# A change to a kernel

A Trainium2 kernel in raw Bass. Each change is traced through the code before it is run; then its result is given, and at the end why.

## The inputs

From the reference program:

~~~python
kernel_name = 'mk_metaformer_d1_conv_nchw512_r4_369be5'
_drawn_inputs = setup_inputs
def setup_inputs(seed: int=0):
    np.random.seed(seed)
    _w = jnp.asarray
    def _rec_inputs():
        import jax
        import jax.numpy as jnp
        _gk = jax.random.key(seed)
        x = -0.000125 + 0.9999 * jax.random.normal(jax.random.fold_in(_gk, 1), (16, 128, 16, 16), jnp.float32)
        return x
    x = _rec_inputs()
    def _L0_conv_setup():
        import jax, jax.numpy as jnp
        import numpy as np
        EPS = 1e-08
        def _compute_W(V, C, eps=EPS):
            W = jnp.eye(C, dtype=V.dtype)
            def step(W, v):
                v = v / (jnp.linalg.norm(v) + eps)
                W = W - 2.0 * jnp.outer(v, v @ W)
                return (W, None)
            W, _ = jax.lax.scan(step, W, V)
            return W
        key = jax.random.key(seed)
        k1, k2 = jax.random.split(key)
        x = jax.random.normal(k1, (16, 128, 16, 16), dtype=jnp.float32)
        V = jax.random.normal(k2, (32, 128), dtype=jnp.float32)
        return {'x': x, 'V': V}
    _L0_conv_all = _L0_conv_setup()
    _L0_conv_in = {k: v for k, v in _L0_conv_all.items() if k in ('V',)}
    del _L0_conv_all
    def _L0_ffn_setup():
        import jax, jax.numpy as jnp
        import numpy as np
        NUM_EXPERTS = 32
        GROUP_SIZE = 4
        NUM_GROUPS = NUM_EXPERTS // GROUP_SIZE
        C_CAP = 1.0
        key = jax.random.key(seed)
        ks = jax.random.split(key, 5)
        B, S, H = (16, 512, 128)
        D_FF = int(H * 4 * (2.0 / 3.0))
        x = jax.random.normal(ks[0], (B, S, H), dtype=jnp.float32)
        W_router = jax.random.normal(ks[1], (H, NUM_EXPERTS), dtype=jnp.float32) * (1.0 / np.sqrt(H))
        b_router = jnp.zeros((NUM_EXPERTS,), dtype=jnp.float32)
        W_up = jax.random.normal(ks[2], (NUM_GROUPS, H, D_FF), dtype=jnp.float32) * (1.0 / np.sqrt(H))
        b_up = jnp.zeros((NUM_GROUPS, D_FF), dtype=jnp.float32)
        W_down = jax.random.normal(ks[3], (NUM_EXPERTS, D_FF, H), dtype=jnp.float32) * (1.0 / np.sqrt(D_FF))
        b_down = jnp.zeros((NUM_EXPERTS, H), dtype=jnp.float32)
        return {'x': x, 'W_router': W_router, 'b_router': b_router, 'W_up': W_up, 'b_up': b_up, 'W_down': W_down, 'b_down': b_down}
    _L0_ffn_all = _L0_ffn_setup()
    _L0_ffn_in = {k: v for k, v in _L0_ffn_all.items() if k in ('W_router', 'b_router', 'W_up', 'b_up', 'W_down', 'b_down')}
    del _L0_ffn_all
    return {'x': x, 'L0_conv_V': _L0_conv_in['V'], 'L0_ffn_W_router': _L0_ffn_in['W_router'], 'L0_ffn_b_router': _L0_ffn_in['b_router'], 'L0_ffn_W_up': _L0_ffn_in['W_up'], 'L0_ffn_b_up': _L0_ffn_in['b_up'], 'L0_ffn_W_down': _L0_ffn_in['W_down'], 'L0_ffn_b_down': _L0_ffn_in['b_down']}
def setup_inputs(seed=0):
    import zlib
    import numpy as np
    out = dict(_drawn_inputs(seed))
    spreads = {'L0_ffn_b_router': (0.0, 0.8), 'L0_ffn_b_up': (0.0, 0.8), 'L0_ffn_b_down': (0.0, 0.765)}
    factors = {}
    for name, (base, spread) in spreads.items():
        noise = np.random.default_rng([zlib.crc32(name.encode()), seed]).standard_normal(out[name].shape)
        drawn = base * np.exp(spread * noise) if base else spread * noise
        out[name] = jnp.asarray(drawn.astype(out[name].dtype))
    for name, factor in factors.items():
        out[name] = (out[name] * factor).astype(out[name].dtype)
    return out
~~~

## The kernel

This version passes the check below. Parts that the changes do not touch are left out, as marked.

~~~python
import numpy as np
from contextlib import ExitStack
import concourse.bass as bass
from concourse import mybir
IMAGES, C, SIDE = 16, 128, 16
PIX = SIDE * SIDE
TOK = IMAGES * PIX
E = 32
K = TOK // E
GROUPS = 8
PER = E // GROUPS
DFF = 341
HH = 32
P = 128
CH = TOK // 512
TPC = 4
TILES = TOK // P
ROW = C + E
FF = [(0, 128), (128, 128), (256, DFF - 256)]
FR = DFF - 256
LEVELS = 5
FLOOR = 2.0 ** -102
LOW_EXP, EXP_ROUNDS, MAN_ROUNDS = -16, 4, 7
ROUNDS = EXP_ROUNDS + MAN_ROUNDS
FULL_EXP_ROUNDS, FULL_MAN_ROUNDS = 7, 23
QUARTERS = P // E
CANDS = 8 * QUARTERS
# ... lines 28 to 39 left out
CH16_COLS = 4 * P
DVE_KEYS = 544
LEAD, CLOSING = 16, 0.8
AHEAD = 16
ACT_KEYS = CH * P - DVE_KEYS
def constants():
    i = np.arange(P)
    a = np.zeros((P, C32_COLS), np.float32)
    a[:, slice(*C32["ident"])] = np.eye(P)
    a[:, slice(*C32["centre"])] = np.eye(P) - 1.0 / P
    a[:HH, slice(*C32["two_eye"])] = 2 * np.eye(HH)
    r = np.arange(HH)
    for l in range(LEVELS):
        m = (r[:, None] >> (l + 1) == r[None, :] >> (l + 1)) & ((r[:, None] >> l & 1) == 0) & ((r[None, :] >> l & 1) == 1)
        a[:HH, C32["merge"][0] + l * HH:C32["merge"][0] + (l + 1) * HH] = m.T
        if l == 0:
            a[:HH, slice(*C32["merge0"])] = m
    a[:, C32["tile_start"][0]] = (i % TILES) * P
    a[:, C32["slot_col"][0]] = i
    b = np.zeros((P, C16_COLS), np.float32)
    b[:, slice(*C16["ident"])] = np.eye(P)
    b[:, slice(*C16["tri"])] = i[:, None] <= i[None, :]
    b[:, slice(*C16["slots"])] = i[None, :]
    h = np.zeros((P, CH16_COLS), np.float16)
    u, e = i // E, i % E
    h[:, 0:P] = e[:, None] == e[None, :]
    h[:, P:2 * P] = (e[:, None] == e[None, :]) & (u[:, None] < u[None, :])
    q, t = i // TILES, i % TILES
    h[:, 2 * P:3 * P] = (q[:, None] == q[None, :]) & (t[:, None] < t[None, :])
    h[:, 3 * P:] = -0.5 * (e[:, None] == e[None, :])
    return a, b.astype(np.float16), h
def metaformer_block(nc, x, V, w_router, b_router, w_up, b_up, w_down, b_down, c32, c16, ch16, out):
    f32, f16, i32 = mybir.dt.float32, mybir.dt.float16, mybir.dt.int32
    ALU, ACT, AX = mybir.AluOpType, mybir.ActivationFunctionType, mybir.AxisListType
    rows = nc.dram_tensor("token_rows", (TOK, ROW), f32, kind="Internal").ap()
    acc = [nc.dram_tensor(f"acc{i}", (TOK, C), f32, kind="Internal").ap() for i in range(2)]
    ctx = ExitStack()
    with ctx:
        def sb(name, shape, dt=f32):
            return ctx.enter_context(nc.sbuf_tensor(name, shape, dt))
        def pb(name, shape, dt=f32):
            return ctx.enter_context(nc.psum_tensor(name, shape, dt))
        def sem(name):
            return ctx.enter_context(nc.semaphore(name))
# ... lines 84 to 86 left out
        def c_(name, n=P):
            return k32[0:n, slice(*C32[name])]
# ... lines 89 to 96 left out
        X = sb("X", [P, CH, 512])
# ... lines 98 to 101 left out
        v_t = sb("v_t", [P, HH])
        v_c = sb("v_c", [HH, C])
        gm = sb("gm", [HH, LEVELS, HH])
# ... lines 105 to 108 left out
        v_vb = sb("v_vb", [HH, C + E])
        t_vb = sb("t_vb", [HH, C + E])
        cb = sb("cb", [P, C + E])
        warm = sb("warm", [1, 2])
        router = sb("router", [P, E])
        router_b = sb("router_b", [P, E])
        stage_w = sb("stage_w", [P, C + 2 * E])
        bn1 = sb("bn1", [P, CH, TPC, 6])
        mv1 = sb("mv1", [P, CH, TPC, 2])
        ve1 = sb("ve1", [P, CH, TPC])
        rs1 = sb("rs1", [P, CH, TPC])
        bn2 = sb("bn2", [P, CH, TPC, 6])
        mv2 = sb("mv2", [P, CH, TPC, 2])
        ve2 = sb("ve2", [P, CH, TPC])
        rs2 = sb("rs2", [P, CH, TPC])
        nb2 = sb("nb2", [P, CH, TPC])
        mhalf = sb("mhalf", [P, TPC])
        x1 = sb("x1", [P, TILES, C])
        xf = sb("xf", [P, TILES, C])
        mx = sb("mx", [P, CH, TPC])
        sm = sb("sm", [P, CH, TPC])
        rsm = sb("rsm", [P, CH, TPC])
        S = sb("S", [P, TILES, E])
# ... lines 132 to 166 left out
        after = sb("after", [P, GROUPS, P], f16)
# ... lines 168 to 181 left out
        xT = xg[:, :, :].rearrange("p e c -> p (e c)")[:, 0:TOK].rearrange("p (g u c) -> p g u c", g=CH, u=TPC)
        lg = act[:, 0, :, :].rearrange("p j n -> p (j n)")[:, 0:CH * P].rearrange("p (g u e) -> p g u e", g=CH, u=TPC)
        pr = act[:, 1, :, :].rearrange("p j n -> p (j n)")[:, 0:CH * P].rearrange("p (g u e) -> p g u e", g=CH, u=TPC)
        y0, y1, ysum, yo = x1, xf, x1, X
        PZ = pb("PZ", [P, 4, 512])
        PT = pb("PT", [P, 2, 512])
        PM = pb("PM", [P, 2, 512])
# ... lines 189 to 192 left out
        s_x = [sem(f"x_loaded{g}") for g in range(CH)]
# ... lines 194 to 196 left out
        s_zero = sem("zero_ready")
        s_set = sem("w_setup_pe")
        s_setv = sem("w_setup_dve")
        s_seta = sem("w_setup_act")
        s_fill = sem("fills_ready")
        s_wst = sem("stage_w_ready")
        s_wones = sem("warm_one_ready")
# ... lines 204 to 220 left out
        s_bias = sem("logits_biased")
# ... lines 222 to 224 left out
        dch = sem("dve_chain")
        ach = sem("act_chain")
        pch = sem("pool_chain")
        s_xt = sem("x_transposed")
        s_xts = sem("x_transposed_in_sbuf")
        s_z = sem("mixed_ready")
        s_st1 = sem("channel_stats_ready")
        s_rs1 = sem("channel_rstd_ready")
        s_x1 = sem("residual_ready")
        s_st2 = sem("token_stats_ready")
        s_rs2 = sem("token_rstd_ready")
        s_xf = sem("normalised_ready")
        s_zfree = sem("mixed_used")
        s_lg = sem("logits_ready")
        s_exp = sem("exp_ready")
# ... lines 240 to 277 left out
        def down_bank(e):
            return (PZ[:, 2, 0:C], PZ[:, 3, 0:C], PM[:, 1, 0:C])[e % 3]
        def b4(t):
            return t.unsqueeze(2).to_broadcast([P, TPC, E])
        def per_chunk(t, g):
            return t[:, g * TPC:(g + 1) * TPC, :]
        @block.sync
        def _(sp):
            sp.dma_start(v_raw[:, :], V).then_inc(s_v, 16)
            sp.dma_start(k32[:, :], c32).then_inc(s_const, 16)
            for g in range(CH):
                sp.dma_start(X[:, g, :].rearrange("p (u n) -> p u n", u=TPC), x_v[g // 2, g % 2]).then_inc(s_x[g], 16)
            sp.dma_start(k16[:, :], c16).then_inc(s_const16, 16)
            sp.dma_start(kh16[:, :], ch16).then_inc(s_const16, 16)
            sp.dma_start(wup[:, :, :], w_up.rearrange("g c f -> c g f")).then_inc(s_wup, 16)
            for j, (f0, fn) in enumerate(FF):
                sp.dma_start(bup[0:fn, j, :], b_up[f0:f0 + fn, :]).then_inc(s_bup, 16)
            for j in range(2):
                sp.dma_start(wdn[:, :, j, :], w_down[:, j * P:(j + 1) * P, :].rearrange("e f c -> f e c")).then_inc(s_wdn, 16)
            sp.dma_start(wdn2[0:FR, :, :], w_down[:, 2 * P:DFF, :].rearrange("e f c -> f e c")).then_inc(s_wdn, 16)
            sp.dma_start(wdn2[FR:FR + 1, :, :], b_down.rearrange("(o e) c -> o e c", o=1)).then_inc(s_wdn, 16)
            sp.wait_ge(s_zero, 1)
            for q in range(4):
                sp.dma_start(acc[1][q * 1024:(q + 1) * 1024, :].rearrange("(p k) c -> p (k c)", p=P), zero[:, :]).then_inc(s_acc1, 16)
            for g in range(CH + 2):
                if g < CH:
                    sp.wait_ge(s_x1, TPC * (g + 1))
                    sp.dma_start(acc_v[0][g], per_chunk(x1, g)).then_inc(s_acc0, 16)
                    sp.wait_ge(s_xf, TPC * (g + 1))
                    sp.dma_start(rows_v[g, :, :, 0:C], per_chunk(xf, g)).then_inc(s_rows_x, 16)
                if g >= 2:
                    sp.wait_ge(s_S, g - 1)
                    sp.dma_start(rows_v[g - 2, :, :, C:ROW], per_chunk(S, g - 2)).then_inc(s_rows_s, 16)
            for i in range(2):
                sp.wait_ge(s_sc[i], 16 * (E // 2))
            for g in range(CH):
                sp.dma_start(per_chunk(y0, g), acc_v[0][g]).then_inc(s_y[g], 16)
                if g == 0:
                    sp.wait_ge(s_rows_x, 16 * CH)
                sp.dma_start(per_chunk(y1, g), acc_v[1][g]).then_inc(s_y[g], 16)
            for g in range(CH):
                sp.wait_ge(s_yo, g + 1)
                sp.dma_start(out_v[g // 2, g % 2], yo[:, g, :].rearrange("p (u n) -> p u n", u=TPC)).then_inc(s_out, 16)
            sp.wait_ge(s_out, 16 * CH)
        @block.gpsimd
        def _(pool):
            nch = [0]
            def link(ins):
                nch[0] += 1
                ins.then_inc(pch, 1)
                pool.wait_ge(pch, nch[0])
            link(nc.gpsimd.memset(mhalf[:, :], -0.5))
            nc.gpsimd.memset(zero[:, :], 0.0).then_inc(s_zero, 1)
            for g in range(CH):
                pool.wait_ge(s_st1, 2 * (g + 1))
                link(nc.gpsimd.tensor_scalar(ve1[:, g, :], mv1[:, g, :, 1], 1e-6, None, ALU.add))
                nc.gpsimd.tensor_tensor(rs1[:, g, :], ve1[:, g, :], mhalf[:, :], ALU.pow).then_inc(s_rs1, 1)
            for g in range(CH + 2):
                if g < CH:
                    pool.wait_ge(s_st2, g + 1)
                    link(nc.gpsimd.tensor_scalar(ve2[:, g, :], mv2[:, g, :, 1], 1e-5, None, ALU.add))
                    link(nc.gpsimd.tensor_tensor(rs2[:, g, :], ve2[:, g, :], mhalf[:, :], ALU.pow))
                    link(nc.gpsimd.tensor_tensor(nb2[:, g, :], mv2[:, g, :, 0], rs2[:, g, :], ALU.mult))
                    nc.gpsimd.tensor_scalar(nb2[:, g, :], nb2[:, g, :], -1.0, None, ALU.mult).then_inc(s_rs2, 1)
                    pool.wait_ge(s_zfree, g + 1)
                    L = lg[:, g, :, :]
                    link(nc.gpsimd.tensor_tensor(L, L, b4(rs2[:, g, :]), ALU.mult))
                    if g == 0:
                        pool.wait_ge(s_router, 32)
                    nc.gpsimd.tensor_tensor(L, L, router_b[:, :].unsqueeze(1).to_broadcast([P, TPC, E]), ALU.add).then_inc(s_bias, 1)
                if g >= 2:
                    pool.wait_ge(s_smr, g - 1)
                    nc.gpsimd.tensor_tensor(per_chunk(S, g - 2), pr[:, g - 2, :, :], b4(rsm[:, g - 2, :]), ALU.mult).then_inc(s_S, 1)
            pool.wait_ge(s_S, CH)
            nc.gpsimd.memset(act[64:P, :, 2, :], 1.0).then_inc(s_fill, 1)
            def gather(e):
                pool.wait_ge(s_idx, e + 1)
                nc.gpsimd.indirect_dma_start(
                    out=xg[:, e, :], out_offset=None, in_=rows[:, :],
                    in_offset=bass.IndirectOffsetOnAxis(ap=idx[:, e:e + 1], axis=0)).then_inc(s_g[e // PER], 16)
            def scatter(e):
                pool.wait_ge(s_eo, e + 1)
                if e >= 2:
                    pool.wait_ge(s_sc[e % 2], 16 * (e // 2))
                nc.gpsimd.indirect_dma_start(
                    out=acc[e % 2][:, :], out_offset=bass.IndirectOffsetOnAxis(ap=idx[:, e:e + 1], axis=0),
                    in_=eo[:, e, :], in_offset=None, compute_op=ALU.add).then_inc(s_sc[e % 2], 16)
            pool.wait_ge(s_rows_x, 16 * CH)
            pool.wait_ge(s_rows_s, 16 * CH)
            pool.wait_ge(s_acc0, 16 * CH)
            pool.wait_ge(s_acc1, 16 * 4)
            gathered = 0
            for e in range(E):
                while gathered < min(E, LEAD + int(CLOSING * e)):
                    gather(gathered)
                    gathered += 1
                scatter(e)
        @block.scalar
        def _(a):
            nch = [0]
            def link(ins):
                nch[0] += 1
                ins.then_inc(ach, 1)
                a.wait_ge(ach, nch[0])
# ... lines 382 to 387 left out
            def copy_x(g):
                a.wait_ge(s_xt, g + 1)
                nc.scalar.activation(xT[:, g, :, :], PT[:, g % 2, :].rearrange("p (u c) -> p u c", u=TPC), ACT.Copy).then_inc(s_xts, 1)
            def normalise(g):
                a.wait_ge(s_rs2, g + 1)
                for u in range(TPC):
                    nc.scalar.activation(xf[:, g * TPC + u, :], x1[:, g * TPC + u, :], ACT.Identity,
                                         bias=nb2[:, g, u:u + 1], scale=rs2[:, g, u:u + 1]).then_inc(s_xf, 1)
            def exps(g):
                a.wait_ge(s_lg, g + 1)
                nc.scalar.activation(pr[:, g, :, :], lg[:, g, :, :], ACT.Exp).then_inc(s_exp, 1)
            for g in range(CH):
                copy_x(g)
            def keys(g):
                a.wait_ge(s_sT, g + 1)
                nc.scalar.activation(key[:, g, :], PM[:, g % 2, 0:P], ACT.Copy, bias=FLOOR).then_inc(s_key, 1)
            for g in range(CH + 3):
                if g < CH:
                    normalise(g)
                if 1 <= g <= CH:
                    exps(g - 1)
                if g >= 3:
                    keys(g - 3)
            a.wait_ge(s_key, CH)
            for j in range(ROUNDS):
                a.wait_ge(s_cand, j + 1)
                with nc.allow_low_precision(reason="a sum of at most ACT_KEYS signs is exact in float16"):
                    nc.scalar.activation(junk_a[:, :], keys2[:, DVE_KEYS:CH * P], ACT.Sign, bias=cand[:, 0:1], scale=-1.0,
                                         accum_out=cnt_a[:, 0:1]).then_inc(s_cnta, 1)
            a.wait_ge(s_selp, 2)
            nc.scalar.activation(selT_v[:, CH // 2:CH, :, :], PT[:, 1, 0:256].bitcast(f16).rearrange("p (g u e) -> p g u e", g=CH // 2, u=TPC),
# ... lines 419 to 442 left out
        def _(v):
            nch = [0]
            def link(ins):
                nch[0] += 1
                ins.then_inc(dch, 1)
                v.wait_ge(dch, nch[0])
            halves = []
            def stats1():
                n = len(halves)
                if n:
                    g, u0, at = halves[-1]
                    v.wait_ge(dch, at)
                    for u in (u0, u0 + 1):
                        ins = nc.vector.bn_aggr(mv1[:, g, u, :], bn1[:, g, u, :])
                    ins.then_inc(s_st1, 1)
                if n < 2 * CH:
                    g, u0 = n // 2, 2 * (n % 2)
                    v.wait_ge(s_xts, g + 1)
                    for u in (u0, u0 + 1):
                        ins = nc.vector.bn_stats(bn1[:, g, u, :], xT[:, g, u, :])
                    nch[0] += 1
                    ins.then_inc(dch, 1)
                    halves.append((g, u0, nch[0]))
            nc.vector.memset(warm[:, 0:1], 1.0).then_inc(s_wones, 1)
            v.wait_ge(s_v, 16)
            nc.vector.scalar_tensor_tensor(v_sq[:, :], v_raw[:, :], 1.0, v_raw[:, :], ALU.mult, ALU.mult, accum_out=v_norm[:, 0:1]).then_inc(s_vsq, 1)
            v.wait_ge(s_const, 16)
            nc.vector.tensor_copy(cb[:, 0:C], centre)
            v.wait_ge(s_set, 1)
            nc.vector.tensor_copy(cb[:, C:C + E], PM[:, 1, 0:E])
            nc.vector.tensor_copy(stage_w[:, C + E:C + 2 * E], PM[:, 1, 0:E]).then_inc(s_setv, 1)
            v.wait_ge(s_seta, 1)
            link(nc.vector.tensor_scalar(v_norm[:, 1:2], v_norm[:, 1:2], 1e-8, None, ALU.add))
            link(nc.vector.reciprocal(v_norm[:, 2:3], v_norm[:, 1:2]))
            nc.vector.tensor_scalar(v_vb[:, 0:C], v_raw[:, :], v_norm[:, 2:3], None, ALU.mult).then_inc(s_setv, 1)
            v.wait_ge(s_set, 2)
            nc.vector.tensor_copy(v_t[:, :], PM[:, 0, 0:HH]).then_inc(s_setv, 1)
            stats1()
            v.wait_ge(s_set, 3)
            link(nc.vector.tensor_tensor(gm[:, :, :], PM[0:HH, 1, 0:HH].unsqueeze(1).to_broadcast([HH, LEVELS, HH]),
                                         c_("merge", HH).rearrange("p (l h) -> p l h", l=LEVELS), ALU.mult))
            link(nc.vector.tensor_tensor(g0[:, :], PM[0:HH, 1, 0:HH], c_("merge0", HH), ALU.mult))
            nc.vector.scalar_tensor_tensor(Tt[:, :], gm[:, 0, :], -4.0, c_("two_eye", HH), ALU.mult, ALU.add)
            nc.vector.scalar_tensor_tensor(Tm[:, :], g0[:, :], -4.0, c_("two_eye", HH), ALU.mult, ALU.add).then_inc(s_setv, 1)
            stats1()
            v.wait_ge(s_set, 4)
            nc.vector.tensor_copy(v_c[:, :], PM[0:HH, 0, 0:C])
            nc.vector.tensor_copy(v_vb[:, C:C + E], PM[0:HH, 0, C:C + E]).then_inc(s_setv, 1)
            for l in range(1, LEVELS):
                stats1()
                v.wait_ge(s_set, 3 + 2 * l)
                nc.vector.tensor_copy(Am[:, :], PM[0:HH, 0, 0:HH]).then_inc(s_setv, 1)
                stats1()
                v.wait_ge(s_set, 4 + 2 * l)
                nc.vector.tensor_tensor(Tm[:, :], Tm[:, :], PM[0:HH, 1, 0:HH], ALU.subtract)
                nc.vector.tensor_tensor(Tt[:, :], Tt[:, :], PM[0:HH, 1, HH:2 * HH], ALU.subtract).then_inc(s_setv, 1)
            n = 2 + 2 * LEVELS
            stats1()
            v.wait_ge(s_set, n + 1)
            nc.vector.tensor_copy(t_vb[:, :], PM[0:HH, 0, 0:C + E]).then_inc(s_setv, 1)
            stats1()
            v.wait_ge(s_set, n + 2)
            nc.vector.tensor_tensor(stage_w[:, 0:C + E], cb[:, :], PM[:, 1, 0:C + E], ALU.subtract).then_inc(s_wst, 1)
            while len(halves) < 2 * CH:
                stats1()
            stats1()
            def zview(g, lo, n):
                return PZ[:, 2 * (g % 2):2 * (g % 2) + 2, 0:2 * (C + 2 * E)].rearrange("p k (w c) -> p k w c", w=2)[:, :, :, lo:lo + n]
            def residual(g):
                v.wait_ge(s_z, g + 1)
                v.wait_ge(s_rs1, g + 1)
                for u in range(TPC):
                    z = PZ[:, 2 * (g % 2) + u // 2, (u % 2) * (C + 2 * E):(u % 2) * (C + 2 * E) + C]
                    nc.vector.scalar_tensor_tensor(x1[:, g * TPC + u, :], z, rs1[:, g, u:u + 1], xT[:, g, u, :],
                                                   ALU.mult, ALU.add).then_inc(s_x1, 1)
            def stats2(g):
                v.wait_ge(s_x1, TPC * (g + 1))
                for u in range(TPC):
                    ins = nc.vector.bn_stats(bn2[:, g, u, :], x1[:, g * TPC + u, :])
                link(ins)
                for u in range(TPC):
                    ins = nc.vector.bn_aggr(mv2[:, g, u, :], bn2[:, g, u, :])
                ins.then_inc(s_st2, 1)
            def b22(t):
                return t.rearrange("p (k w) -> p k w", k=2).unsqueeze(3).to_broadcast([P, 2, 2, E])
            def logits(g):
                L22 = lg[:, g, :, :].rearrange("p (k w) e -> p k w e", k=2)
                ins = nc.vector.tensor_tensor(L22, zview(g, C, E), b22(rs1[:, g, :]), ALU.mult)
                nch[0] += 1
                ins.then_inc(dch, 1)
                return nch[0]
            def logits_sum(g, at):
                L22 = lg[:, g, :, :].rearrange("p (k w) e -> p k w e", k=2)
                v.wait_ge(dch, at)
                nc.vector.tensor_tensor(L22, L22, zview(g, C + E, E), ALU.add).then_inc(s_zfree, 1)
            def less_max(g):
                v.wait_ge(s_bias, g + 1)
                link(nc.vector.tensor_reduce(mx[:, g, :], lg[:, g, :, :], AX.X, ALU.max))
                nc.vector.tensor_tensor(lg[:, g, :, :], lg[:, g, :, :], b4(mx[:, g, :]), ALU.subtract).then_inc(s_lg, 1)
            def softmax_scale(g):
                v.wait_ge(s_exp, g + 1)
                link(nc.vector.tensor_reduce(sm[:, g, :], pr[:, g, :, :], AX.X, ALU.add))
                nc.vector.reciprocal(rsm[:, g, :], sm[:, g, :]).then_inc(s_smr, 1)
            for g in range(CH + 2):
                if g < CH:
                    residual(g)
                    at = logits(g)
                    stats2(g)
                    logits_sum(g, at)
                if 1 <= g <= CH:
                    less_max(g - 1)
                if 2 <= g <= CH + 1:
                    softmax_scale(g - 2)
            v.wait_ge(s_key, CH)
            nc.vector.memset(cand[:, :], 2.0 ** (LOW_EXP + 2 ** (EXP_ROUNDS - 1))).then_inc(s_cand, 1)
            REACHED = float(K - 2 * ACT_KEYS)
            for j in range(ROUNDS):
                v.wait_ge(s_cand, j + 1)
                nc.vector.tensor_scalar(junk[:, :], keys2[:, 0:DVE_KEYS], cand[:, 0:1], None, ALU.is_ge, ALU.add, accum_out=cnt[:, 0:1]).then_inc(s_cnt, 1)
                v.wait_ge(s_sum, j + 1)
                if j < EXP_ROUNDS:
# ... lines 564 to 616 left out
                def full_link(ins, i=0, each=0):
                    nfull[0] += 1
                    ins.then_inc(s_full, 1)
                    v.wait_ge(s_full, i * each + nfull[0])
                def full_count(n):
                    nc.vector.tensor_scalar(gt[:, :], keys2, above[:, 0:1], None, ALU.is_ge, ALU.add, accum_out=cnt[:, 0:1]).then_inc(s_fcnt, 1)
                    v.wait_ge(s_fsum, n)
# ... lines 624 to 659 left out
            def one_hot(g):
                link(nc.vector.tensor_scalar(after[:, g, :], slots16, base[:, g:g + 1], None, ALU.is_ge))
                nc.vector.scalar_tensor_tensor(onehot[:, g, :], slots16, bend[:, g:g + 1], after[:, g, :], ALU.is_lt, ALU.mult).then_inc(s_oh, 1)
            def token_number(e):
                if e >= E:
                    return
                v.wait_ge(s_find, e + 1)
                link(nc.vector.tensor_scalar(junk2[:, :], PZ[:, e % 2, 0:P], c_("slot_col"), None, ALU.is_le, ALU.add,
                                             accum_out=below[:, e:e + 1]))
                nc.vector.tensor_tensor(idx[:, e:e + 1], below[:, e:e + 1], PZ[:, e % 2, P:P + 1], ALU.add).then_inc(s_idx, 1)
                if e % PER == PER - 1 and e // PER + 2 < GROUPS:
                    one_hot(e // PER + 2)
# ... lines 672 to 675 left out
            for e in range(E):
                v.wait_ge(s_dn, e + 1)
                nc.vector.tensor_scalar(eo[:, e, :], down_bank(e), xg[:, e, C + e:C + e + 1], None, ALU.mult).then_inc(s_eo, 1)
                token_number(e + AHEAD)
            for g in range(CH):
                v.wait_ge(s_y[g], 32)
                nc.vector.tensor_tensor(per_chunk(ysum, g), per_chunk(y0, g), per_chunk(y1, g), ALU.add).then_inc(s_ys, 1)
        @block.tensor
        def _(pe):
            mm = nc.tensor.matmul
            half = [0]
            def x_transpose():
                g, u0 = half[0] // 2, 2 * (half[0] % 2)
                half[0] += 1
                if g == CH:
                    return
                if u0 == 0:
                    pe.wait_ge(s_x[g], 16)
                    if g >= 2:
                        pe.wait_ge(s_xts, g - 1)
                for u in (u0, u0 + 1):
                    ins = nc.tensor.transpose(PT[:, g % 2, u * P:(u + 1) * P], X[:, g, u * P:(u + 1) * P], ident)
                if u0:
                    ins.then_inc(s_xt, 1)
            pe.wait_ge(s_const, 16)
            pe.wait_ge(s_router, 32)
            v_n = v_vb[:, 0:C]
            mm(PM[:, 1, 0:E], centre, router[:, :], start=True, stop=True).then_inc(s_set, 1)
            x_transpose()
            x_transpose()
            pe.wait_ge(s_setv, 2)
            nc.tensor.transpose(PM[:, 0, 0:HH], v_n, c_("ident", HH)[:, 0:HH]).then_inc(s_set, 1)
            pe.wait_ge(s_setv, 3)
            mm(PM[0:HH, 1, 0:HH], v_t[:, :], v_t[:, :], start=True, stop=True).then_inc(s_set, 1)
            x_transpose()
            mm(PM[0:HH, 0, 0:C + E], v_t[:, :], cb[:, :], start=True, stop=True).then_inc(s_set, 1)
            x_transpose()
            pe.wait_ge(s_setv, 5)
            for l in range(1, LEVELS):
                mm(PM[0:HH, 0, 0:HH], gm[:, l, :], Tm[:, :], start=True, stop=True).then_inc(s_set, 1)
                x_transpose()
                pe.wait_ge(s_setv, 4 + 2 * l)
                mm(PM[0:HH, 1, 0:HH], Tt[:, :], Am[:, :], start=True, stop=True)
                mm(PM[0:HH, 1, HH:2 * HH], Am[:, :], Tt[:, :], start=True, stop=True).then_inc(s_set, 1)
                x_transpose()
                pe.wait_ge(s_setv, 5 + 2 * l)
            n = 3 + 2 * LEVELS
            mm(PM[0:HH, 0, 0:C + E], Tt[:, :], v_vb[:, :], start=True, stop=True).then_inc(s_set, 1)
            x_transpose()
            pe.wait_ge(s_setv, n + 1)
            mm(PM[:, 1, 0:C + E], v_c[:, :], t_vb[:, :], start=True, stop=True).then_inc(s_set, 1)
            while half[0] < 2 * CH:
                x_transpose()
            def keys_transpose(g):
                pe.wait_ge(s_S, g + 1)
                if g >= 2:
                    pe.wait_ge(s_key, g - 1)
                nc.tensor.transpose(PM[:, g % 2, 0:P], per_chunk(S, g).rearrange("p u e -> p (u e)"), ident).then_inc(s_sT, 1)
            pe.wait_ge(s_wst, 1)
            for g in range(CH + 3):
                if g < CH:
                    if g >= 2:
                        pe.wait_ge(s_zfree, g - 1)
                    W_ = C + 2 * E
                    for u in range(TPC):
                        ins = mm(PZ[:, 2 * (g % 2) + u // 2, (u % 2) * W_:(u % 2 + 1) * W_], X[:, g, u * P:(u + 1) * P], stage_w[:, :],
                                 start=True, stop=True)
                    ins.then_inc(s_z, 1)
                if g >= 3:
                    keys_transpose(g - 3)
            pe.wait_ge(s_key, CH)
            pe.wait_ge(s_const16, 32)
            for j in range(ROUNDS):
                pe.wait_ge(s_cnt, j + 1)
                mm(PM[:, 0, 0:1], same_expert, cnt[:, 0:1], start=True, stop=False)
                pe.wait_ge(s_cnta, j + 1)
                mm(PM[:, 0, 0:1], half_same_expert, cnt_a[:, 0:1], start=False, stop=True).then_inc(s_sum, 1)
            pe.wait_ge(s_top8, 1)
            nc.tensor.transpose(PT[0:8, 0, 0:P], top8[:, :], ident).then_inc(s_top8t, 1)
# ... lines 755 to 793 left out
            def find(e):
                if e >= E:
                    return
                g, q = e // PER, e % PER
                pe.wait_ge(s_oh, g + 1)
                if e == 0:
                    pe.wait_ge(s_cuma, GROUPS // 2)
                if e >= 2:
                    pe.wait_ge(s_idx, e - 1)
                r = slice(q * TILES, (q + 1) * TILES)
                mm(PZ[:, e % 2, 0:P + 1], onehot[r, g, :], cum[r, g, 0:P + 1], start=True, stop=True).then_inc(s_find, 1)
            for e in range(AHEAD - PER):
                find(e)
            def gathered_transpose(g):
                pe.wait_ge(s_g[g], 16 * PER)
                if g >= 1:
                    pe.wait_ge(s_gTs, g)
                for q in range(PER):
                    ins = nc.tensor.transpose(PT[:, 0, q * P:(q + 1) * P], xg[:, g * PER + q, 0:C], ident)
                ins.then_inc(s_gT, 1)
            def up(g):
                pe.wait_ge(s_gTs, g + 1)
                for j, (f0, fn) in enumerate(FF):
                    n = 3 * g + j
                    if n >= 2:
                        pe.wait_ge(s_act, n - 1)
                    dst = PT[0:fn, 1, :] if n % 2 == 0 else PM[0:fn, 0, :]
                    mm(dst, wup[:, g, f0:f0 + fn], xgT[:, g % 2, :], start=True, stop=True).then_inc(s_up, 1)
            def down(g):
                pe.wait_ge(s_act, 3 * (g + 1))
                for q in range(PER):
                    e = g * PER + q
                    if e >= 3:
                        pe.wait_ge(s_eo, e - 2)
                    for j in range(3):
                        w = wdn[:, e, j, :] if j < 2 else wdn2[:, e, :]
                        k = P if j < 2 else FR + 1
                        ins = mm(down_bank(e), act[0:k, g % 2, j, q * P:(q + 1) * P], w, start=(j == 0), stop=(j == 2))
                    ins.then_inc(s_dn, 1)
                    find(e + AHEAD)
# ... lines 834 to 852 left out
_INS = ["x", "L0_conv_V", "L0_ffn_W_router", "L0_ffn_b_router", "L0_ffn_W_up", "L0_ffn_b_up", "L0_ffn_W_down", "L0_ffn_b_down"]
def kernel(**inputs):
# ... lines 855 to 861 left out
    args = [nc.dram_tensor(f"in_{n}", a.shape, mybir.dt.from_np(a.dtype), kind="ExternalInput").ap() for n, a in arrays.items()]
    out = nc.dram_tensor("out_0", (IMAGES, C, PIX), mybir.dt.float32, kind="ExternalOutput").ap()
# ... lines 864 to 867 left out
~~~

## The check

Each version is built for the chip and then run in the instruction-level simulator with its race detector on. The run must end, and the outputs must be finite and agree with the reference within bounds. A version can fail by a data race, a semaphore race, a deadlock, NaN or inf, wrong values, a read of memory that it has not written, or a refusal by the build. The simulator fills memory that was never written with NaN and refuses most reads of bytes that still belong to an earlier tile. The race detector takes semaphore waits and drains, with what follows from them, as order. Queue order serves between TensorE's matmuls and transposes, except in the row-tile case below; on another engine it does not order a compute instruction's write after an earlier compute instruction's read, whatever the distance. It also counts as data races, when nothing orders them, two engines on one PSUM bank and 32-partition quadrant, reads included; two matmuls from different row tiles of one tiling mode into one bank and quadrant; and two Pool instructions in which different Q7 cores both read or both write the same 16 partitions, the cores being counted from each operand's start partition. A wait on an engine's compute instruction covers its earlier compute instructions. Most reads of SBUF or PSUM bytes last written under another tensor's name are refused, padding included.

## Change 1, to the kernel above

~~~diff
--- before.py
+++ after.py
@@ -40,6 +40,8 @@
 CH16_COLS = 4 * P
 DVE_KEYS = 544
 LEAD, CLOSING = 16, 0.8
+XAHEAD = 4
+KEYS_LAG = 5
 AHEAD = 16
 ACT_KEYS = CH * P - DVE_KEYS
 def constants():
@@ -121,11 +123,12 @@
         mv2 = sb("mv2", [P, CH, TPC, 2])
         ve2 = sb("ve2", [P, CH, TPC])
         rs2 = sb("rs2", [P, CH, TPC])
+        mneg = sb("mneg", [P, CH, TPC])
         nb2 = sb("nb2", [P, CH, TPC])
         mhalf = sb("mhalf", [P, TPC])
         x1 = sb("x1", [P, TILES, C])
         xf = sb("xf", [P, TILES, C])
-        mx = sb("mx", [P, CH, TPC])
+        mn = sb("mn", [P, CH, TPC])
         sm = sb("sm", [P, CH, TPC])
         rsm = sb("rsm", [P, CH, TPC])
         S = sb("S", [P, TILES, E])
@@ -197,6 +200,7 @@
         s_zero = sem("zero_ready")
         s_set = sem("w_setup_pe")
         s_setv = sem("w_setup_dve")
+        s_vc = sem("v_products_ready")
         s_seta = sem("w_setup_act")
         s_fill = sem("fills_ready")
         s_wst = sem("stage_w_ready")
@@ -328,23 +332,25 @@
                 pool.wait_ge(pch, nch[0])
             link(nc.gpsimd.memset(mhalf[:, :], -0.5))
             nc.gpsimd.memset(zero[:, :], 0.0).then_inc(s_zero, 1)
-            for g in range(CH):
-                pool.wait_ge(s_st1, 2 * (g + 1))
+            def channel_rstd(g):
+                pool.wait_ge(s_st1, TPC * (g + 1))
                 link(nc.gpsimd.tensor_scalar(ve1[:, g, :], mv1[:, g, :, 1], 1e-6, None, ALU.add))
                 nc.gpsimd.tensor_tensor(rs1[:, g, :], ve1[:, g, :], mhalf[:, :], ALU.pow).then_inc(s_rs1, 1)
+            for g in range(XAHEAD):
+                channel_rstd(g)
             for g in range(CH + 2):
                 if g < CH:
                     pool.wait_ge(s_st2, g + 1)
-                    link(nc.gpsimd.tensor_scalar(ve2[:, g, :], mv2[:, g, :, 1], 1e-5, None, ALU.add))
                     link(nc.gpsimd.tensor_tensor(rs2[:, g, :], ve2[:, g, :], mhalf[:, :], ALU.pow))
-                    link(nc.gpsimd.tensor_tensor(nb2[:, g, :], mv2[:, g, :, 0], rs2[:, g, :], ALU.mult))
-                    nc.gpsimd.tensor_scalar(nb2[:, g, :], nb2[:, g, :], -1.0, None, ALU.mult).then_inc(s_rs2, 1)
+                    nc.gpsimd.tensor_tensor(nb2[:, g, :], mneg[:, g, :], rs2[:, g, :], ALU.mult).then_inc(s_rs2, 1)
                     pool.wait_ge(s_zfree, g + 1)
                     L = lg[:, g, :, :]
                     link(nc.gpsimd.tensor_tensor(L, L, b4(rs2[:, g, :]), ALU.mult))
                     if g == 0:
                         pool.wait_ge(s_router, 32)
-                    nc.gpsimd.tensor_tensor(L, L, router_b[:, :].unsqueeze(1).to_broadcast([P, TPC, E]), ALU.add).then_inc(s_bias, 1)
+                    nc.gpsimd.tensor_tensor(L, L, router_b[:, :].unsqueeze(1).to_broadcast([P, TPC, E]), ALU.subtract).then_inc(s_bias, 1)
+                if 2 <= g < 2 + CH - XAHEAD:
+                    channel_rstd(XAHEAD - 2 + g)
                 if g >= 2:
                     pool.wait_ge(s_smr, g - 1)
                     nc.gpsimd.tensor_tensor(per_chunk(S, g - 2), pr[:, g - 2, :, :], b4(rsm[:, g - 2, :]), ALU.mult).then_inc(s_S, 1)
@@ -395,19 +401,24 @@
                                          bias=nb2[:, g, u:u + 1], scale=rs2[:, g, u:u + 1]).then_inc(s_xf, 1)
             def exps(g):
                 a.wait_ge(s_lg, g + 1)
-                nc.scalar.activation(pr[:, g, :, :], lg[:, g, :, :], ACT.Exp).then_inc(s_exp, 1)
-            for g in range(CH):
+                for u in range(TPC):
+                    ins = nc.scalar.activation(pr[:, g, u, :], lg[:, g, u, :], ACT.Exp, bias=mn[:, g, u:u + 1], scale=-1.0,
+                                               accum_out=sm[:, g, u:u + 1])
+                ins.then_inc(s_exp, 1)
+            for g in range(XAHEAD):
                 copy_x(g)
             def keys(g):
                 a.wait_ge(s_sT, g + 1)
                 nc.scalar.activation(key[:, g, :], PM[:, g % 2, 0:P], ACT.Copy, bias=FLOOR).then_inc(s_key, 1)
-            for g in range(CH + 3):
+            for g in range(CH + KEYS_LAG):
+                if g + XAHEAD < CH:
+                    copy_x(g + XAHEAD)
+                if 1 <= g <= CH:
+                    exps(g - 1)
                 if g < CH:
                     normalise(g)
-                if 1 <= g <= CH:
-                    exps(g - 1)
-                if g >= 3:
-                    keys(g - 3)
+                if g >= KEYS_LAG:
+                    keys(g - KEYS_LAG)
             a.wait_ge(s_key, CH)
             for j in range(ROUNDS):
                 a.wait_ge(s_cand, j + 1)
@@ -446,72 +457,71 @@
                 nch[0] += 1
                 ins.then_inc(dch, 1)
                 v.wait_ge(dch, nch[0])
-            halves = []
-            def stats1():
-                n = len(halves)
-                if n:
-                    g, u0, at = halves[-1]
+            tiles, waiting = [0], []
+            def join_stats1():
+                if waiting:
+                    t, at = waiting.pop()
                     v.wait_ge(dch, at)
-                    for u in (u0, u0 + 1):
-                        ins = nc.vector.bn_aggr(mv1[:, g, u, :], bn1[:, g, u, :])
-                    ins.then_inc(s_st1, 1)
-                if n < 2 * CH:
-                    g, u0 = n // 2, 2 * (n % 2)
-                    v.wait_ge(s_xts, g + 1)
-                    for u in (u0, u0 + 1):
-                        ins = nc.vector.bn_stats(bn1[:, g, u, :], xT[:, g, u, :])
+                    nc.vector.bn_aggr(mv1[:, t // TPC, t % TPC, :], bn1[:, t // TPC, t % TPC, :]).then_inc(s_st1, 1)
+            def stats1(n=1):
+                for _ in range(n):
+                    join_stats1()
+                    g, u = tiles[0] // TPC, tiles[0] % TPC
+                    if u == 0:
+                        v.wait_ge(s_xts, g + 1)
+                    nc.vector.bn_stats(bn1[:, g, u, :], xT[:, g, u, :]).then_inc(dch, 1)
                     nch[0] += 1
-                    ins.then_inc(dch, 1)
-                    halves.append((g, u0, nch[0]))
+                    waiting.append((tiles[0], nch[0]))
+                    tiles[0] += 1
             nc.vector.memset(warm[:, 0:1], 1.0).then_inc(s_wones, 1)
             v.wait_ge(s_v, 16)
             nc.vector.scalar_tensor_tensor(v_sq[:, :], v_raw[:, :], 1.0, v_raw[:, :], ALU.mult, ALU.mult, accum_out=v_norm[:, 0:1]).then_inc(s_vsq, 1)
             v.wait_ge(s_const, 16)
             nc.vector.tensor_copy(cb[:, 0:C], centre)
             v.wait_ge(s_set, 1)
-            nc.vector.tensor_copy(cb[:, C:C + E], PM[:, 1, 0:E])
-            nc.vector.tensor_copy(stage_w[:, C + E:C + 2 * E], PM[:, 1, 0:E]).then_inc(s_setv, 1)
+            nc.vector.tensor_scalar(cb[:, C:C + E], PM[:, 1, 0:E], -1.0, None, ALU.mult)
+            nc.vector.tensor_scalar(stage_w[:, C + E:C + 2 * E], PM[:, 1, 0:E], -1.0, None, ALU.mult).then_inc(s_setv, 1)
             v.wait_ge(s_seta, 1)
             link(nc.vector.tensor_scalar(v_norm[:, 1:2], v_norm[:, 1:2], 1e-8, None, ALU.add))
             link(nc.vector.reciprocal(v_norm[:, 2:3], v_norm[:, 1:2]))
             nc.vector.tensor_scalar(v_vb[:, 0:C], v_raw[:, :], v_norm[:, 2:3], None, ALU.mult).then_inc(s_setv, 1)
             v.wait_ge(s_set, 2)
             nc.vector.tensor_copy(v_t[:, :], PM[:, 0, 0:HH]).then_inc(s_setv, 1)
-            stats1()
             v.wait_ge(s_set, 3)
-            link(nc.vector.tensor_tensor(gm[:, :, :], PM[0:HH, 1, 0:HH].unsqueeze(1).to_broadcast([HH, LEVELS, HH]),
-                                         c_("merge", HH).rearrange("p (l h) -> p l h", l=LEVELS), ALU.mult))
+            nc.vector.tensor_tensor(gm[:, :, :], PM[0:HH, 1, 0:HH].unsqueeze(1).to_broadcast([HH, LEVELS, HH]),
+                                    c_("merge", HH).rearrange("p (l h) -> p l h", l=LEVELS), ALU.mult)
             link(nc.vector.tensor_tensor(g0[:, :], PM[0:HH, 1, 0:HH], c_("merge0", HH), ALU.mult))
             nc.vector.scalar_tensor_tensor(Tt[:, :], gm[:, 0, :], -4.0, c_("two_eye", HH), ALU.mult, ALU.add)
             nc.vector.scalar_tensor_tensor(Tm[:, :], g0[:, :], -4.0, c_("two_eye", HH), ALU.mult, ALU.add).then_inc(s_setv, 1)
-            stats1()
             v.wait_ge(s_set, 4)
-            nc.vector.tensor_copy(v_c[:, :], PM[0:HH, 0, 0:C])
-            nc.vector.tensor_copy(v_vb[:, C:C + E], PM[0:HH, 0, C:C + E]).then_inc(s_setv, 1)
+            nc.vector.tensor_copy(v_c[:, :], PZ[0:HH, 0, 0:C])
+            nc.vector.tensor_copy(v_vb[:, C:C + E], PZ[0:HH, 0, C:C + E]).then_inc(s_vc, 1)
             for l in range(1, LEVELS):
-                stats1()
+                if l > 2:
+                    stats1()
                 v.wait_ge(s_set, 3 + 2 * l)
                 nc.vector.tensor_copy(Am[:, :], PM[0:HH, 0, 0:HH]).then_inc(s_setv, 1)
-                stats1()
+                if l > 1:
+                    stats1()
                 v.wait_ge(s_set, 4 + 2 * l)
                 nc.vector.tensor_tensor(Tm[:, :], Tm[:, :], PM[0:HH, 1, 0:HH], ALU.subtract)
                 nc.vector.tensor_tensor(Tt[:, :], Tt[:, :], PM[0:HH, 1, HH:2 * HH], ALU.subtract).then_inc(s_setv, 1)
             n = 2 + 2 * LEVELS
-            stats1()
+            stats1(1)
             v.wait_ge(s_set, n + 1)
             nc.vector.tensor_copy(t_vb[:, :], PM[0:HH, 0, 0:C + E]).then_inc(s_setv, 1)
-            stats1()
+            stats1(2)
             v.wait_ge(s_set, n + 2)
             nc.vector.tensor_tensor(stage_w[:, 0:C + E], cb[:, :], PM[:, 1, 0:C + E], ALU.subtract).then_inc(s_wst, 1)
-            while len(halves) < 2 * CH:
-                stats1()
-            stats1()
+            stats1(XAHEAD * TPC - tiles[0])
+            join_stats1()
             def zview(g, lo, n):
                 return PZ[:, 2 * (g % 2):2 * (g % 2) + 2, 0:2 * (C + 2 * E)].rearrange("p k (w c) -> p k w c", w=2)[:, :, :, lo:lo + n]
             def residual(g):
-                v.wait_ge(s_z, g + 1)
                 v.wait_ge(s_rs1, g + 1)
                 for u in range(TPC):
+                    if u % 2 == 0:
+                        v.wait_ge(s_z, 2 * g + u // 2 + 1)
                     z = PZ[:, 2 * (g % 2) + u // 2, (u % 2) * (C + 2 * E):(u % 2) * (C + 2 * E) + C]
                     nc.vector.scalar_tensor_tensor(x1[:, g * TPC + u, :], z, rs1[:, g, u:u + 1], xT[:, g, u, :],
                                                    ALU.mult, ALU.add).then_inc(s_x1, 1)
@@ -519,38 +529,55 @@
                 v.wait_ge(s_x1, TPC * (g + 1))
                 for u in range(TPC):
                     ins = nc.vector.bn_stats(bn2[:, g, u, :], x1[:, g * TPC + u, :])
-                link(ins)
+                nch[0] += 1
+                ins.then_inc(dch, 1)
+                return nch[0]
+            def aggregate(g, at):
+                v.wait_ge(dch, at)
                 for u in range(TPC):
                     ins = nc.vector.bn_aggr(mv2[:, g, u, :], bn2[:, g, u, :])
-                ins.then_inc(s_st2, 1)
+                nch[0] += 1
+                ins.then_inc(dch, 1)
+                return nch[0]
+            def for_rstd(g, at):
+                v.wait_ge(dch, at)
+                nc.vector.tensor_scalar(mneg[:, g, :], mv2[:, g, :, 0], -1.0, None, ALU.mult)
+                nc.vector.tensor_scalar(ve2[:, g, :], mv2[:, g, :, 1], 1e-5, None, ALU.add).then_inc(s_st2, 1)
             def b22(t):
                 return t.rearrange("p (k w) -> p k w", k=2).unsqueeze(3).to_broadcast([P, 2, 2, E])
             def logits(g):
                 L22 = lg[:, g, :, :].rearrange("p (k w) e -> p k w e", k=2)
-                ins = nc.vector.tensor_tensor(L22, zview(g, C, E), b22(rs1[:, g, :]), ALU.mult)
+                nc.vector.tensor_tensor(L22, zview(g, C, E), b22(rs1[:, g, :]), ALU.mult).then_inc(dch, 1)
                 nch[0] += 1
-                ins.then_inc(dch, 1)
                 return nch[0]
             def logits_sum(g, at):
                 L22 = lg[:, g, :, :].rearrange("p (k w) e -> p k w e", k=2)
                 v.wait_ge(dch, at)
                 nc.vector.tensor_tensor(L22, L22, zview(g, C + E, E), ALU.add).then_inc(s_zfree, 1)
-            def less_max(g):
+            def largest(g):
                 v.wait_ge(s_bias, g + 1)
-                link(nc.vector.tensor_reduce(mx[:, g, :], lg[:, g, :, :], AX.X, ALU.max))
-                nc.vector.tensor_tensor(lg[:, g, :, :], lg[:, g, :, :], b4(mx[:, g, :]), ALU.subtract).then_inc(s_lg, 1)
+                nc.vector.tensor_reduce(mn[:, g, :], lg[:, g, :, :], AX.X, ALU.min).then_inc(s_lg, 1)
             def softmax_scale(g):
                 v.wait_ge(s_exp, g + 1)
-                link(nc.vector.tensor_reduce(sm[:, g, :], pr[:, g, :, :], AX.X, ALU.add))
                 nc.vector.reciprocal(rsm[:, g, :], sm[:, g, :]).then_inc(s_smr, 1)
             for g in range(CH + 2):
+                more = 1 <= g <= CH - XAHEAD
                 if g < CH:
                     residual(g)
-                    at = logits(g)
-                    stats2(g)
-                    logits_sum(g, at)
+                    product = logits(g)
+                    stats = stats2(g)
+                    logits_sum(g, product)
                 if 1 <= g <= CH:
-                    less_max(g - 1)
+                    largest(g - 1)
+                if more:
+                    stats1(1)
+                if g < CH:
+                    stats = aggregate(g, stats)
+                if more:
+                    stats1(3)
+                if g < CH:
+                    for_rstd(g, stats)
+                join_stats1()
                 if 2 <= g <= CH + 1:
                     softmax_scale(g - 2)
             v.wait_ge(s_key, CH)
@@ -683,56 +710,52 @@
         @block.tensor
         def _(pe):
             mm = nc.tensor.matmul
-            half = [0]
-            def x_transpose():
-                g, u0 = half[0] // 2, 2 * (half[0] % 2)
-                half[0] += 1
-                if g == CH:
-                    return
-                if u0 == 0:
-                    pe.wait_ge(s_x[g], 16)
-                    if g >= 2:
-                        pe.wait_ge(s_xts, g - 1)
-                for u in (u0, u0 + 1):
+            tiles = [0]
+            def x_transpose(n=1):
+                for _ in range(n):
+                    g, u = tiles[0] // TPC, tiles[0] % TPC
+                    tiles[0] += 1
+                    if u == 0:
+                        pe.wait_ge(s_x[g], 16)
+                        if g >= 2:
+                            pe.wait_ge(s_xts, g - 1)
                     ins = nc.tensor.transpose(PT[:, g % 2, u * P:(u + 1) * P], X[:, g, u * P:(u + 1) * P], ident)
-                if u0:
-                    ins.then_inc(s_xt, 1)
+                    if u == TPC - 1:
+                        ins.then_inc(s_xt, 1)
             pe.wait_ge(s_const, 16)
             pe.wait_ge(s_router, 32)
             v_n = v_vb[:, 0:C]
             mm(PM[:, 1, 0:E], centre, router[:, :], start=True, stop=True).then_inc(s_set, 1)
-            x_transpose()
-            x_transpose()
             pe.wait_ge(s_setv, 2)
             nc.tensor.transpose(PM[:, 0, 0:HH], v_n, c_("ident", HH)[:, 0:HH]).then_inc(s_set, 1)
+            x_transpose(1)
             pe.wait_ge(s_setv, 3)
             mm(PM[0:HH, 1, 0:HH], v_t[:, :], v_t[:, :], start=True, stop=True).then_inc(s_set, 1)
-            x_transpose()
-            mm(PM[0:HH, 0, 0:C + E], v_t[:, :], cb[:, :], start=True, stop=True).then_inc(s_set, 1)
-            x_transpose()
-            pe.wait_ge(s_setv, 5)
+            mm(PZ[0:HH, 0, 0:C + E], v_t[:, :], cb[:, :], start=True, stop=True).then_inc(s_set, 1)
+            x_transpose(1)
             for l in range(1, LEVELS):
+                pe.wait_ge(s_setv, 2 + 2 * l)
                 mm(PM[0:HH, 0, 0:HH], gm[:, l, :], Tm[:, :], start=True, stop=True).then_inc(s_set, 1)
-                x_transpose()
-                pe.wait_ge(s_setv, 4 + 2 * l)
+                x_transpose(1)
+                pe.wait_ge(s_setv, 3 + 2 * l)
                 mm(PM[0:HH, 1, 0:HH], Tt[:, :], Am[:, :], start=True, stop=True)
                 mm(PM[0:HH, 1, HH:2 * HH], Am[:, :], Tt[:, :], start=True, stop=True).then_inc(s_set, 1)
-                x_transpose()
-                pe.wait_ge(s_setv, 5 + 2 * l)
-            n = 3 + 2 * LEVELS
+                x_transpose(1)
+            n = 2 + 2 * LEVELS
+            pe.wait_ge(s_setv, n)
+            pe.wait_ge(s_vc, 1)
             mm(PM[0:HH, 0, 0:C + E], Tt[:, :], v_vb[:, :], start=True, stop=True).then_inc(s_set, 1)
-            x_transpose()
+            x_transpose(1)
             pe.wait_ge(s_setv, n + 1)
             mm(PM[:, 1, 0:C + E], v_c[:, :], t_vb[:, :], start=True, stop=True).then_inc(s_set, 1)
-            while half[0] < 2 * CH:
-                x_transpose()
+            x_transpose(XAHEAD * TPC - tiles[0])
             def keys_transpose(g):
                 pe.wait_ge(s_S, g + 1)
                 if g >= 2:
                     pe.wait_ge(s_key, g - 1)
                 nc.tensor.transpose(PM[:, g % 2, 0:P], per_chunk(S, g).rearrange("p u e -> p (u e)"), ident).then_inc(s_sT, 1)
             pe.wait_ge(s_wst, 1)
-            for g in range(CH + 3):
+            for g in range(CH + KEYS_LAG):
                 if g < CH:
                     if g >= 2:
                         pe.wait_ge(s_zfree, g - 1)
@@ -740,9 +763,12 @@
                     for u in range(TPC):
                         ins = mm(PZ[:, 2 * (g % 2) + u // 2, (u % 2) * W_:(u % 2 + 1) * W_], X[:, g, u * P:(u + 1) * P], stage_w[:, :],
                                  start=True, stop=True)
-                    ins.then_inc(s_z, 1)
-                if g >= 3:
-                    keys_transpose(g - 3)
+                        if u % 2:
+                            ins.then_inc(s_z, 1)
+                if g + XAHEAD < CH:
+                    x_transpose(TPC)
+                if g >= KEYS_LAG:
+                    keys_transpose(g - KEYS_LAG)
             pe.wait_ge(s_key, CH)
             pe.wait_ge(s_const16, 32)
             for j in range(ROUNDS):
~~~

### Trace

1. Hunks in order.
   - Constants `XAHEAD = 4` and `KEYS_LAG = 5`; CH is 4096/512 = 8.
   - New `mneg` [P,8,4] f32; `mx` becomes `mn`, the same size; new semaphore `s_vc`.
   - Pool: `channel_rstd` is split over two loops and waits `TPC*(g+1)` on `s_st1`. The ve2 and negation instructions are gone, and the bias is subtracted.
   - ACT: four Exp per chunk with `accum_out`; copies of x spread; `exps` before `normalise`; keys lag 5.
   - DVE: statistics per tile; router columns negated; `gm` without link; v_c read from PZ bank 0; `s_z` counted in halves; `aggregate` and `for_rstd` split; min instead of max.
   - PE: transposes per tile; a product moved to `PZ[0:HH, 0, 0:C + E]`; changed `s_setv` waits; two `s_z` increments per chunk; transposes inside the main loop.

2. Set-up counts. DVE increments `s_setv` at stage_w (1), v_vb (2), v_t (3), Tm (4). Then Am gives 3+2l and Tt gives 4+2l, so l=1 is 5, 6 and l=4 is 11, 12; t_vb gives 13. PE waits 2, 3, then `2 + 2 * l` = 4 at l=1 and 10 at l=4, `3 + 2 * l` = 5 and 11, then n=12 and 13. PE's `s_set` runs 1, 2, 3, 4, then 5..12, 13, 14. DVE waits 3+2l and 4+2l, and 13 and 14 with its n=12. The counts match.

3. Does a removed wait expose PM? The l-th product into PM bank 0 follows `s_setv` ≥ 2+2l, which covers the previous Am copy and both subtracts. Bank 1 products follow 3+2l, at l=1 after the gm and g0 reads (4). The product for t_vb follows 12. Every PM read is ahead of the next write to its bank.

4. The moved product: PE writes PZ bank 0, partitions 0..31, and sets `s_set` 4; DVE waits 4 and reads it. The next PZ bank 0 writer is the chunk-0 mixing matmul, behind `pe.wait_ge(s_wst, 1)`, a later DVE instruction. The reads v_c and `v_vb[:, C:C+E]` are covered by `s_vc`, and PE has `pe.wait_ge(s_vc, 1)` before using `v_vb[:, C:C+E]` and v_c. The bytes are read under their own tensor name. Both PZ products have K=128, so no second row tile arises.

5. Is `gm[:, 0, :]` read too soon, now that its link is gone? The g0 instruction behind it still links, and a wait on a compute instruction covers earlier compute ones on its engine. Tt is therefore ordered after gm. PE reads gm after `s_setv` 4. Tm and Tt updates wait for the `s_set` of products that themselves waited on DVE, so read-after-write is covered too.

6. Transposes. PE tiles in set-up: 1 + 1 + 8 + 1 = 11, then 16−11 = 5. In the main loop g=0..3 adds groups 4..7. PT bank g%2 is rewritten after `s_xts` ≥ g−1, that is, after copy g−2. Group 4 needs 3, group 5 needs 4 (both in the ACT prologue); group 6 needs 5 (ACT g=0) and group 7 needs 6 (ACT g=1). `s_xt` is one per group, as `copy_x` expects. Mixing chunk 4 at iteration 4 follows the wait on `s_x[4]` from iteration 0. Four ACT lines before the copies are partly left out; v_norm's root lies among them.

7. DVE statistics before the main loop: l=2 one, l=3 two, l=4 two, then 1 and 2 = 8, then 16−8 = 8, and a join. Tile 0 at l=2 needs `s_xts` 1: PE has issued tiles 0..3 by the end of l=1, before waiting for l=2. Tile 4, after Am at l=4, needs group 1, issued by the end of l=3. No cycle forms. `s_st1` reaches 16 and Pool's prologue waits 4, 8, 12, 16.

8. Main loop, possible deadlock.
   - DVE g=0: rs1 ≥ 1, `s_z` 1 and 2. `for_rstd(0)` gives `s_st2` 1.
   - DVE g=1: `largest(0)` needs bias 1, from Pool trip 0, needing st2 1 and zfree 1. Group 4 statistics need `s_xts` 5, from ACT trip 0 after PE trip 0.
   - ACT trip 1: copy 5, exps(0) on `s_lg` 1, normalise(1).
   - DVE g=2: `softmax_scale(0)` needs `s_exp` 1; group 5 needs ACT trip 1's copy, issued before its exps.
   - Pool trip 2 waits `s_st1` 20, reached at the end of DVE g=1, then `s_smr` 1. That yields rs1 5, needed by residual(4).
   - DVE g=4: group 7 needs ACT trip 3's copy, behind exps(1) and normalise(2), all earlier.
   - residual(7) needs rs1 8 from Pool trip 5, which needs st2 6 and `s_smr` 3 from trip 4, both met before DVE g=7.
   - Last: DVE g=8 does largest(7); ACT trip 8 exps(7); DVE g=9 softmax_scale(7).
   
   The waits all point backwards.

9. Keys: PE trip 5 transposes S chunk 0 after its mixing matmuls; ACT trip 5 reads it. Both loops end at 12, chunk 7. PE trip 7 (chunk 2) needs `s_S` 3, from Pool trip 4 after DVE g=4. It also needs `s_key` 1. Both come earlier.

10. PSUM conflict from half-counted `s_z`? At `s_z` 2g+1 DVE reads bank 2(g%2) while PE writes bank 2(g%2)+1. The Trainium skill's PSUM page makes a collision a matter of bank and quadrant; the banks differ. Two waits precede the logits' view of both banks. Chunk g+2 waits `s_zfree` g+1, set by the last DVE reader.

11. Pool operands: ve2 and mneg come from DVE; `s_st2` sits on ve2, after mneg. rs2 is linked before nb2 and the scaling of L. nb2 is read only by ACT, after `s_rs2`. All operands of the changed Pool instructions are SBUF and start at partition 0, so in them each core keeps its own 16 partitions.

12. DVE chain: bn2 to mv2 by `aggregate`'s wait on dch, mv2 to mneg/ve2 by `for_rstd`'s. Tile statistics join through stored counts. dch is incremented by DVE alone, in order.

13. Values. cb's router columns and stage_w's last columns are both negated. v_vb, t_vb and PM columns C.. derive linearly from cb, so stage_w columns C..C+E are negated. Hence L = −(logit without bias); subtracting router_b gives −logits. `mn` = min = −max; Exp of −L + mn is exp(logit − max). `bias=mn`, `scale=-1.0` match the skill's ScalarE form func(scale·in + bias).

14. `sm` is now written by ACT's `accum_out`, one fresh column for each g and u. Does it start from zero? `cnt_a` is reused every round with the same operand and gives right counts, so prior contents are not added. DVE reads sm after `s_exp`, on the fourth Exp, covering the other three. `pr` reaches Pool through s_exp and s_smr.

15. Late reuse: lg and pr lie in `act` columns 0..1023 of each half, clear of j=2. Their later overwriting comes after s_S, s_key and counting rounds, which follow s_exp. `mneg` adds 128 bytes. Whether unseen lines name `mx` cannot be read; nothing printed does.

16. Weighing: no fault was found. The riskiest new access is the product in PZ bank 0, closed by `pe.wait_ge(s_wst, 1)` and `pe.wait_ge(s_vc, 1)`; next is the sign reversal, closed by the matching subtract, min and `scale=-1.0`. The forecast is that the version runs to the end and agrees with the reference.

Verdict before the run: it passes the check (chance of passing: 90 in 100).

### Result

The version passed the check.

## Why change 1 passed

A near version deadlocked:

~~~text
DeadlockException: Deadlock detected!
simulate(): machine quiescent with 70 timeline(s) still parked — deadlock:
  core 0 I-1754: parked on SemWait { wait: SyncWait { sync_type: semaphore, id: 148, ant_name: Some("x_transposed_in_sbuf"), wait_mode: sem_ge_imm, wait_value: Some(6), wait_reg: None }, receive_overhead_ns: 29 }
  core 0 I-179: parked on SemWait { wait: SyncWait { sync_type: semaphore, id: 150, ant_name: Some("channel_stats_ready"), wait_mode: sem_ge_imm, wait_value: Some(16), wait_reg: None }, receive_overhead_ns: 35 }
[cut]
~~~

From that version to this one:

~~~diff
--- before.py
+++ after.py
@@ -458,18 +458,20 @@
                 ins.then_inc(dch, 1)
                 v.wait_ge(dch, nch[0])
-            tiles = []
+            tiles, waiting = [0], []
+            def join_stats1():
+                if waiting:
+                    t, at = waiting.pop()
+                    v.wait_ge(dch, at)
+                    nc.vector.bn_aggr(mv1[:, t // TPC, t % TPC, :], bn1[:, t // TPC, t % TPC, :]).then_inc(s_st1, 1)
             def stats1(n=1):
                 for _ in range(n):
-                    t = len(tiles)
-                    if t:
-                        v.wait_ge(dch, tiles[-1])
-                        nc.vector.bn_aggr(mv1[:, (t - 1) // TPC, (t - 1) % TPC, :], bn1[:, (t - 1) // TPC, (t - 1) % TPC, :]).then_inc(s_st1, 1)
-                    if t < TILES:
-                        g, u = t // TPC, t % TPC
-                        if u == 0:
-                            v.wait_ge(s_xts, g + 1)
-                        nc.vector.bn_stats(bn1[:, g, u, :], xT[:, g, u, :]).then_inc(dch, 1)
-                        nch[0] += 1
-                        tiles.append(nch[0])
+                    join_stats1()
+                    g, u = tiles[0] // TPC, tiles[0] % TPC
+                    if u == 0:
+                        v.wait_ge(s_xts, g + 1)
+                    nc.vector.bn_stats(bn1[:, g, u, :], xT[:, g, u, :]).then_inc(dch, 1)
+                    nch[0] += 1
+                    waiting.append((tiles[0], nch[0]))
+                    tiles[0] += 1
             nc.vector.memset(warm[:, 0:1], 1.0).then_inc(s_wones, 1)
             v.wait_ge(s_v, 16)
@@ -512,5 +514,6 @@
             v.wait_ge(s_set, n + 2)
             nc.vector.tensor_tensor(stage_w[:, 0:C + E], cb[:, :], PM[:, 1, 0:C + E], ALU.subtract).then_inc(s_wst, 1)
-            stats1(XAHEAD * TPC - len(tiles))
+            stats1(XAHEAD * TPC - tiles[0])
+            join_stats1()
             def zview(g, lo, n):
                 return PZ[:, 2 * (g % 2):2 * (g % 2) + 2, 0:2 * (C + 2 * E)].rearrange("p k (w c) -> p k w c", w=2)[:, :, :, lo:lo + n]
@@ -573,8 +576,7 @@
                 if more:
                     stats1(3)
-                if g == CH - XAHEAD + 1:
-                    stats1()
                 if g < CH:
                     for_rstd(g, stats)
+                join_stats1()
                 if 2 <= g <= CH + 1:
                     softmax_scale(g - 2)
~~~

It could most easily have broken at the hand-over of the sixteenth tile's statistics. Each `stats1` trip aggregates the previous tile, so after `stats1(XAHEAD * TPC - tiles[0])` only 15 `bn_aggr` have incremented `s_st1`. Pool's prologue, `for g in range(XAHEAD): channel_rstd(g)`, ends on `pool.wait_ge(s_st1, TPC * (g + 1))`, 16 at g=3. The `join_stats1()` after that `stats1` call supplies the sixteenth.

The near version lacked it. There tile 15 was left to be aggregated by the next `stats1`, in DVE trip 1, behind `largest(0)`. That waits for `s_bias` 1, which Pool produces only after its prologue: a cycle. The message shows it: I-179 is parked on `channel_stats_ready` at 16. I-1754, parked on `x_transposed_in_sbuf` at 6, is likely PE's group 7 transpose: ACT made five copies and stopped in `normalise(0)`, waiting for Pool's rs2. The rule, from the code and the message, is that a wait ends only if its increments do not lie behind what it releases.

In the main loop the same duty falls to `join_stats1()` after `for_rstd`: it brings `s_st1` to 20 at the end of DVE trip 1, before trip 2's softmax.

On a chip. No chip run of this version is shown, and a pass in the simulator leaves that open.

The trace in hindsight. The forecast was right. Step 7 decided it: 8 + 8 tiles "and a join" give `s_st1` 16 against Pool's 4, 8, 12, 16; step 8 carries the count to 20 and orders the main loop. Recounted, both hold. Step 16 names the PZ bank 0 product as riskiest, not this join.

Step 6 is false in one count: "Four ACT lines before the copies are partly left out"; the mark reads `# ... lines 382 to 387 left out`, six lines. Nothing rested on it.

Step 14 inferred that `accum_out` starts afresh from `cnt_a`; the pass supports it. Step 15 left open whether unseen lines use `mx`; the build settles that.

To carry over. When a pipelined statistic is finished one call late and the consumer's loop is split into a prologue, count the increments delivered before the first wait that the producer itself depends on, and find the line that flushes the last one.
